# A change to a kernel

A Trainium2 kernel in raw Bass. Each change is traced through the code before it is run; then its result is given, and at the end why.

## The inputs

From the reference program:

~~~python
kernel_name = 'mk_seq_preln_d1_jaxref_r4_89ed1e'
_drawn_inputs = setup_inputs
def setup_inputs(seed: int=0):
    np.random.seed(seed)
    _w = jnp.asarray
    def _L0_attn_setup():
        import jax, jax.numpy as jnp
        import numpy as np
        ALPHA = 1.2
        A = 1.0
        BANDWIDTH = 1.0
        D_INTRINSIC = 2
        SPHERE_RADIUS = 1.0
        NUM_HEADS = 16
        HIDDEN = 256
        HEAD_DIM = HIDDEN // NUM_HEADS
        EPS = 1e-07
        def _l2norm(t):
            n = jnp.sqrt(jnp.sum(t * t, axis=-1, keepdims=True))
            return t / jnp.maximum(n, 1e-12)
        key = jax.random.key(seed)
        k1, k2, k3, k4, k5 = jax.random.split(key, 5)
        B, S = (2, 512)
        scale = 0.02
        return {'x': jax.random.normal(k1, (B, S, HIDDEN), dtype=jnp.float32), 'w_qkv': jax.random.normal(k2, (3 * HIDDEN, HIDDEN), dtype=jnp.float32) * scale, 'b_qkv': jnp.zeros((3 * HIDDEN,), dtype=jnp.float32), 'w_out': jax.random.normal(k3, (HIDDEN, HIDDEN), dtype=jnp.float32) * scale, 'b_out': jnp.zeros((HIDDEN,), dtype=jnp.float32)}
    _L0_attn_in = _L0_attn_setup()
    def _L0_ffn_setup():
        import jax, jax.numpy as jnp
        import numpy as np
        TOP_K = 2
        key = jax.random.key(seed)
        ks = jax.random.split(key, 8)
        B, S, D = (2, 512, 256)
        N_r, N_s = (16, 2)
        u = jax.random.normal(ks[0], (B, S, D), dtype=jnp.float32)
        centroids = jax.random.normal(ks[1], (N_r, D), dtype=jnp.float32)
        expert_biases = jnp.zeros((N_r,), dtype=jnp.float32)
        Wr = jax.random.normal(ks[2], (N_r, D, D), dtype=jnp.float32) * (1.0 / np.sqrt(D))
        br = jax.random.normal(ks[3], (N_r, D), dtype=jnp.float32) * 0.01
        Ws = jax.random.normal(ks[4], (N_s, D, D), dtype=jnp.float32) * (1.0 / np.sqrt(D))
        bs = jax.random.normal(ks[5], (N_s, D), dtype=jnp.float32) * 0.01
        return {'u': u, 'centroids': centroids, 'expert_biases': expert_biases, 'Wr': Wr, 'br': br, 'Ws': Ws, 'bs': bs}
    _L0_ffn_in = _L0_ffn_setup()
    _d = {'L0_attn_x': _L0_attn_in['x'], 'L0_attn_w_qkv': _L0_attn_in['w_qkv'], 'L0_attn_b_qkv': _L0_attn_in['b_qkv'], 'L0_attn_w_out': _L0_attn_in['w_out'], 'L0_attn_b_out': _L0_attn_in['b_out'], 'L0_ffn_centroids': _L0_ffn_in['centroids'], 'L0_ffn_expert_biases': _L0_ffn_in['expert_biases'], 'L0_ffn_Wr': _L0_ffn_in['Wr'], 'L0_ffn_br': _L0_ffn_in['br'], 'L0_ffn_Ws': _L0_ffn_in['Ws'], 'L0_ffn_bs': _L0_ffn_in['bs']}
    _x0 = _d['L0_attn_x']
    _d['L0_attn_x'] = jax.random.normal(jax.random.fold_in(jax.random.key(seed), 1), (2, 2048, 256), dtype=_x0.dtype)
    del _x0
    return _d
def setup_inputs(seed=0):
    import zlib
    import numpy as np
    out = dict(_drawn_inputs(seed))
    spreads = {'L0_attn_b_qkv': (0.0, 0.1),
     'L0_attn_b_out': (0.0, 0.1),
     'L0_ffn_expert_biases': (0.0, 0.8)}
    factors = {'L0_attn_w_qkv': 8.0, 'L0_ffn_br': 8.0, 'L0_ffn_bs': 8.0}
    for name, (base, spread) in spreads.items():
        noise = np.random.default_rng([zlib.crc32(name.encode()), seed]).standard_normal(out[name].shape)
        drawn = base * np.exp(spread * noise) if base else spread * noise
        out[name] = jnp.asarray(drawn.astype(out[name].dtype))
    for name, factor in factors.items():
        out[name] = (out[name] * factor).astype(out[name].dtype)
    return out
~~~

## The kernel

This version passes the check below. Parts that the changes do not touch are left out, as marked.

~~~python
import concourse.bass as bass
from concourse import mybir
from contextlib import ExitStack
def pre_ln_arccos_attention_moe_kernel(nc, x, w_qkv, b_qkv, w_out, b_out, centroids, expert_biases,
# ... lines 5 to 10 stand in the diff
    B, S, D = x.shape
    P = 128
    HD = 16
    H = D // HD
    NH = B * H
    KT = S // P
    BT = KT // 2
    NB = 2 * NH
    KC = D // P
    NR = Wr.shape[0]
    NS = Ws.shape[0]
    G = 4
    NG = B * S // (G * P)
    GPB = NG // B
# ... lines 25 to 27 left out
    POWER = -2.0 - 1.2
    LN_EPS = 1e-5
    TINY = 1e-12
    x_rows = x.rearrange("b s d -> (b s) d")
    out_rows = out.rearrange("b s d -> (b s) d")
# ... lines 33 to 38 stand in the diff
    expert_w = nc.dram_tensor("expert_w", (NC, P, KC, 2 * D), fp32, kind="Internal").ap()
    ctx = ExitStack()
    with ctx:
# ... lines 42 to 45 left out
        def sem(name):
            return ctx.enter_context(nc.semaphore(name))
        X = sb("X", [P, 2, BT, S], fp32)
        V = sb("V", [P, NH, KT, HD], fp32)
        stacks = sb("stacks", [P, 2, 2, S], bf16)
        vp = sb("vp", [P, BT, 32], fp32)
        ncol = sb("ncol", [P, BT], fp32)
# ... lines 53 to 59 stand in the diff
        order = sb("order", [P, NR], fp32)
        rows2 = sb("rows2", [P, 2, D], fp32)
# ... lines 62 to 64 left out
        small2 = sb("small2", [P, 256], fp32)
        ident = sb("ident", [P, P], fp32)
        identb = sb("identb", [P, P], bf16)
# ... lines 68 to 71 left out
        def carve(dims, dt=fp32, parts=P):
            n = 1
            for d in dims:
                n *= d
            words = n if dt == fp32 else n // 2
            v = flat[0:parts, at[0]:at[0] + words]
            at[0] += words
            assert at[0] <= 2 * BT * S
            if dt != fp32:
                v = v.bitcast(dt)
            if len(dims) == 1:
                return v
            names = "abcd"[:len(dims)]
            return v.rearrange("p (" + " ".join(names) + ") -> p " + " ".join(names),
                               **{m: d for m, d in zip(names, dims)})
# ... lines 87 to 93 stand in the diff
        xin = [carve([G, D]) for _ in range(2)]
        xn = [carve([G, D]) for _ in range(2)]
        xn_t = [carve([KC, GT]) for _ in range(2)]
        sq = [carve([2 * D]) for _ in range(2)]
# ... lines 98 to 119 left out
        b_in = sem("b_in")
        bias_ok = sem("bias_ok")
# ... lines 122 to 146 left out
        parts_out = [sem(f"parts_out{m}") for m in range(2)]
# ... lines 148 to 150 left out
        def wait(engine, semaphore, value):
            if not isinstance(value, int) or value > 0:
                engine.wait_ge(semaphore, value)
        held = sem("held")
# ... lines 155 to 162 stand in the diff
            bank = banks[i % 2]
            if i < 6:
                return w_t[:, :, i * P:(i + 1) * P], bank[:, 0:KC * P].rearrange("p (k n) -> p k n", k=KC)
            if i == 6:
                return wo_t[:, :, :], bank.rearrange("p (k n) -> p k n", k=KC)
            return cen_t[:, :, :], bank[:, 0:KC * NR].rearrange("p (k n) -> p k n", k=KC)
        def on(stage, k, j):
            if real(k, j):
                stage(k, j)
# ... lines 172 to 183 stand in the diff
                for _ in range(times):
                    sp.dma_start(stacks[row:row + HD, 0, buf, :],
# ... lines 186 to 195 stand in the diff
            for c in range(4):
                for p in range(3):
                    dst = qk_parts[c // 2, p, bass.ds((k // (GPB // 2)) * H + c % 2 * 8, 8), :,
                                   bass.ds((k % (GPB // 2)) * 2 * GT + m * GT, GT)]
                    sp.dma_start(dst, parts_t[m][:, p * 4 + c, :]).then_inc(parts_out[m], 16)
        with nc.Block() as block:
            @block.gpsimd
            def _(pool):
# ... lines 204 to 214 left out
                nc.gpsimd.memset(vp[:, :, :], 0.0).then_inc(made, 1)
                pool.wait_ge(made, 7)
                for m in (ident, identb):
                    nc.gpsimd.affine_select(out=m[:, :], in_=m[:, :], compare_op=ALU.not_equal, fill=1.0,
                                            base=0, pattern=[[-1, P]], channel_multiplier=1).then_inc(made, 1)
                nc.gpsimd.memset(vp[:, :, 17:18], 1.0).then_inc(made, 1)
# ... lines 221 to 226 stand in the diff
                    wait(pool, low_ok, t - 1)
                    nc.gpsimd.tensor_tensor(rest[j % 2], qn[j % 2], parts[j % 4][:, 0, :],
                                            ALU.subtract).then_inc(rest_ok, 1)
# ... lines 230 to 237 left out
                def slot(k, j):
                    if j % G == 0 and real(k, j + 2 * G):
                        next_rows(k, j // G + 2)
                    on(remainder, k, j - 1)
                    on(low, k, j - 2)
                slots(pool, slot)
            @block.sync
            def _(sp):
                for m in range(2):
# ... lines 247 to 253 stand in the diff
                    sp.dma_start(dst, src).then_inc(e_in, 16)
# ... lines 255 to 268 stand in the diff
                    act.wait_ge(w_ps, i + 1)
                    dst, src = weight_piece(i)
                    nc.scalar.activation(dst, src, ACT.Copy).then_inc(w_sb[0], 1)
# ... lines 272 to 305 left out
                def slot(k, j):
                    on(evacuate, k, j - 4)
                    on(squares, k, j)
                    on(norms, k, j)
                    on(high, k, j - 1)
                    on(middle, k, j - 2)
                    if j % G == G - 1 and real(k, j + G + 1):
                        deviations(k, j // G + 2)
                    if j % G == 2 and real(k, j + G - 2):
                        copies(k, j // G + 1)
# ... lines 316 to 320 left out
            def _(dve):
# ... lines 322 to 378 left out
                def slot(k, j):
                    on(biased, k, j)
                    on(evacuate, k, j - 4)
                    on(sums, k, j)
                    q = j % G
                    if q < 2 and real(k, j + G - q):
                        centre(k, j // G + 1, q * G // 2, (q + 1) * G // 2)
# ... lines 386 to 398 stand in the diff
                    nc.vector.tensor_copy(dst, src).then_inc(w_sb[1], 1)
# ... lines 400 to 405 left out
            def _(pe):
# ... lines 407 to 458 left out
                def slot(k, j):
                    on(parts_rows, k, j - 4)
                    on(project, k, j)
                    if j % G == 2 and real(k, j + G - 2):
                        rows_t(k, j // G + 1)
                rows_t(0, 0)
                slots(pe, slot)
                pe.wait_ge(b3_in, 48)
        nc.disable_value_cache = True
        ps_sum = banks[0]
# ... lines 469 to 474 stand in the diff
        first_act = sem("first_act")
# ... lines 476 to 479 left out
        sums_ok = sem("sums_ok")
        atan_ok = sem("atan_ok")
        log2_ok = sem("log2_ok")
        score_ok = sem("score_ok")
        nc_ok = sem("nc_ok")
        vp_ok = sem("vp_ok")
# ... lines 486 to 489 left out
        LAST = NB // 4 - 1
        SIDE = (LAST + 1) // 2
# ... lines 492 to 507 left out
        def small(*dims):
# ... lines 509 to 511 left out
            v = small2[:, cut[0]:cut[0] + n]
            cut[0] += n
            return v.rearrange("p (a d) -> p a d", a=2) if dims else v
        s_stat, s_mean = small(6), small(2)
# ... lines 516 to 521 stand in the diff
        en_in = sem("en_in")
        en_sum = sem("en_sum")
# ... lines 524 to 550 left out
        LOG_PIECES = ((0, 4), (4, 8))
        HALF_PIECES = ((0, 2), (2, 4), (4, 6), (6, 8))
# ... lines 553 to 558 stand in the diff
        scl = carve([256])
        raw = carve([KC, GT])
# ... lines 561 to 592 left out
        ps_y, ps_u, ps_l, ps_g = banks[3], banks[4], banks[5], banks[6]
        ps_l = ps_l[:, 0:NR]
# ... lines 595 to 621 left out
        def clips(n, i):
            if isinstance(n, int) and n == 1:
                return PER * ((BT if i < EARLY else 2 * BT) + i + 1)
            return n * 2 * BT * PER + PER * (i + 1)
        def mults(n, i):
            if isinstance(n, int) and n == 0:
# ... lines 628 to 640 stand in the diff
            for m in range(4):
                emit(SIDE, m, "tail")
            with engine.Fori(SIDE + 1, LAST) as k:
                for m in range(4):
                    emit(k, m, "tail")
            for m in range(4):
                emit(LAST, m, "tail")
        def expert(k, m):
# ... lines 649 to 654 stand in the diff
            return isinstance(k, int) and 4 * k + m == NB - 1
        with nc.Block() as block:
            @block.sync
            def _(sp):
# ... lines 659 to 703 left out
                def side_after(k, m):
                    side_chunks(k, m)
                    if m == 3:
# ... lines 707 to 712 stand in the diff
                        side_before(k, m)
                    if beside == "weights":
                        if isinstance(k, int) and k == 0:
                            for e, dst in enumerate((e_nat[:, :, :], e_other)):
                                sp.dma_start(dst, Ws[e].rearrange("(c p) d -> p c d", p=P)).then_inc(en_in, 16)
# ... lines 718 to 723 stand in the diff
                        for c in range(NC):
                            sp.dma_start(we_t[c], expert_w[c, :, :, 0:D if c == NC - 1 else 2 * D]).then_inc(t_in, 16)
                        for dst, row in sum_rows:
                            for own, q in sum_halves:
                                sp.dma_start(dst[own:own + 4 * (H - 1), :],
                                             head_out[H:NH - 1, :, row, q].rearrange("h j s -> (h j) s")).then_inc(t_sums, 16)
# ... lines 730 to 752 left out
                    if beside == "weights":
                        hold(sp, et_ok, expert(k, m) + 1)
                        if isinstance(k, int) and k == 0:
                            dst = expert_w[NC - 1, :, :, 0:D]
                        else:
# ... lines 758 to 768 stand in the diff
                def cosines(dst, m, i, q0, n):
                    buf = m // 2 % 2
                    keys = (m % 2 * BT + i) * P
# ... lines 772 to 806 left out
                def side_work(k, m):
                    t2 = k - SIDE
                    if m == 0:
                        pe.wait_ge(side_attn, t2 + 1)
                        for h in range(2):
                            dst = ps_misc[:, h * D:(h + 1) * D]
# ... lines 813 to 819 stand in the diff
                        for h in range(2):
                            for c in range(KC):
                                mm = nc.tensor.transpose(ps_misc[:, (h * KC + c) * P:(h * KC + c + 1) * P],
                                                         side_u[:, h, c * P:(c + 1) * P], ident[:, :])
                        mm.then_inc(side_u_ps, 1)
                        pe.wait_ge(side_ut, t2 + 1)
                        for h in range(2):
# ... lines 827 to 833 stand in the diff
                        for h in range(2):
                            mm = nc.tensor.transpose(ps_misc[0:NX, h * P:(h + 1) * P], gate2[:, h, :], ident[:, :])
# ... lines 836 to 841 stand in the diff
                    else:
                        pe.wait_ge(en_in, (expert(k, m) + 2) * 16)
                    for kc in range(KC):
                        for oc in range(KC):
                            mm = nc.tensor.transpose(ps_misc[:, (kc * KC + oc) * P:(kc * KC + oc + 1) * P],
                                                     e_nat[:, oc, kc * P:(kc + 1) * P], ident[:, :])
                    mm.then_inc(et_ps, 1)
                def emit(k, m, beside):
# ... lines 850 to 866 left out
                    if beside == "tail" and not starts(k, m) and not ends(k, m):
                        side_work(k, m)
# ... lines 869 to 874 stand in the diff
                        side_chunk(k, c, h)
                    if beside == "weights":
                        weights(k, m)
# ... lines 878 to 890 left out
            def _(dve):
# ... lines 892 to 899 left out
                def mult(k, m, i):
                    n = 4 * k + m
                    first = mults(n, i) - PER
                    for piece, (a, b) in enumerate(HALF_PIECES):
                        if i == a:
                            dve.wait_ge(half_ok, n * len(HALF_PIECES) + piece + 1)
                    for j in range(PER):
# ... lines 907 to 925 stand in the diff
                def link(ins):
                    steps[0] = steps[0] + 1
                    ins.then_inc(side_step, 1)
# ... lines 929 to 999 left out
                def side_work(k, m):
                    if m == 0:
                        side_residual(k)
                    if m == 1:
# ... lines 1004 to 1009 stand in the diff
                        dve.wait_ge(en_in, 32)
                        nc.vector.tensor_tensor(e_nat[:, :, :], e_nat[:, :, :], e_other, ALU.add).then_inc(en_sum, 1)
                    dve.wait_ge(et_ps, expert(k, m) + 1)
                    wait(dve, et_out, expert(k, m) * 16)
                    nc.vector.tensor_scalar(e_t, ps_misc.rearrange("p (k n) -> p k n", k=KC),
                                            1.0 / NS if shared else 1.0, None, ALU.mult).then_inc(et_ok, 1)
                def emit(k, m, beside):
                    todo = halves(m) if beside == "tail" else []
                    if ends(k, m):
                        for c, h in todo:
# ... lines 1020 to 1026 stand in the diff
                    if m % 2 == 1:
                        head = 2 * k + m // 2
                        dve.wait_ge(sum_ps, (head + 1) * KT)
                        wait(dve, head_stored, head * 16)
                        nc.vector.tensor_copy(evac[:, :], ps_sum).then_inc(sum_ok, 1)
                    if beside == "tail" and not starts(k, m):
                        if m == 0:
                            steps[0] = SCALE_STEPS + (k - SIDE) * PAIR_STEPS
                        side_work(k, m)
# ... lines 1036 to 1044 stand in the diff
                        side_gather(k, c, h)
                    if beside == "weights":
                        weights(k, m)
# ... lines 1048 to 1063 left out
            def _(pool):
                def square(k, m, i):
                    pool.wait_ge(cos_ok, clips(4 * k + m, i))
                    own = X[:, m % 2, i, :]
                    nc.gpsimd.tensor_tensor(own, own, own, ALU.mult).then_inc(square_ok, 1)
                def emit(k, m, beside):
# ... lines 1070 to 1075 stand in the diff
                    nc.gpsimd.tensor_tensor(own, own, own, ALU.mult).then_inc(first_pool, 1)
                for i in range(BT):
# ... lines 1078 to 1080 left out
            def _(act):
# ... lines 1082 to 1089 left out
                def halves(k, m):
# ... lines 1091 to 1095 left out
                    for a, b in HALF_PIECES:
                        own = tiles(m, a, b)
                        nc.scalar.activation(own, own, ACT.Sigmoid, scale=-0.5).then_inc(half_ok, 1)
                def angles(k, m):
                    n = 4 * k + m
                    for a, b in ATAN_PIECES:
# ... lines 1102 to 1108 stand in the diff
                    own = tiles(m, 0, BT)
                    nc.scalar.activation(own, own, ACT.Ln, bias=theta_c, scale=-2.0).then_inc(log2_ok, 1)
                    act.wait_ge(log2_ok, n + 1)
                    if ends(k, m):
                        act.wait_ge(vp_ok, n * len(EXP_PIECES))
                        for a, b in LAST_PIECES:
                            for i in range(a, b):
                                own = X[:, m % 2, i, :]
                                ins = nc.scalar.activation(own, own, ACT.Exp, scale=POWER, accum_out=ncol[:, i:i + 1])
# ... lines 1118 to 1127 stand in the diff
                        act.wait_ge(side_log, k - SIDE + 1)
                        nc.scalar.activation(s_inv, s_log, ACT.Exp, scale=-0.5).then_inc(side_inv, 1)
                    if beside == "tail" and m == 2:
                        act.wait_ge(side_l_ok, k - SIDE + 1)
                        nc.scalar.activation(s_exp, s_exp, ACT.Exp).then_inc(side_exp, 1)
                    if has(k, m + 1):
                        logs(k, m + 1)
                        halves(k, m + 1)
                        angles(k, m + 1)
                def first_square(i):
                    act.wait_ge(cos_ok, clips(0, i))
                    own = X[:, 0, i, :]
                    nc.scalar.activation(own, own, ACT.Square).then_inc(first_act, 1)
                def first_logs(i):
                    if i in POOL_FIRST:
                        act.wait_ge(first_pool, POOL_FIRST.index(i) + 1)
                    else:
# ... lines 1145 to 1150 stand in the diff
                first_square(2)
# ... lines 1152 to 1170 left out
        l_ps = sem("l_ps")
# ... lines 1172 to 1187 left out
        with nc.Block() as block:
# ... lines 1189 to 1246 left out
                def emit(k):
                    last = isinstance(k, int) and k == GPB - 1
                    if not last:
                        hold(sp, attn_ok, k * G + G)
                        load_sums(k + 1)
                        load_scales(k + 1)
                    for j in range(G):
                        if j == G - 2 and not last:
                            hold(sp, x1_ok, (k + 1) * G)
                            load_x(k + 1)
                        store(k, j)
                blocks(sp, emit)
            @block.tensor
            def _(pe):
# ... lines 1261 to 1277 left out
                def u_rows(k, j):
# ... lines 1279 to 1281 left out
                    for c in range(KC):
                        mm = nc.tensor.transpose(ps_u[:, c * P:(c + 1) * P], u[:, c * P:(c + 1) * P], ident[:, :])
                    mm.then_inc(u_ps, 1)
                def logits(k, j):
                    t = k * G + j
                    pe.wait_ge(ut_ok, t + 1)
# ... lines 1288 to 1294 stand in the diff
                    wait(pe, gt_ok, t)
                    nc.tensor.transpose(ps_gt[0:6 * NX, 0:P], gate_p[j % 2].rearrange("p a e -> p (a e)"),
                                        identb[:, :]).then_inc(g_ps, 1)
                def experts(k, j, c):
                    wait(pe, e_ok, (k * G + j) * STEPS + (-4, -2, -1, 2, 4, 6, 8, 10, 12)[c])
# ... lines 1300 to 1313 left out
                def emit(k):
                    for j in range(G):
                        nk, nj = (k, j + 1) if j < G - 1 else (k + 1, 0)
                        more = not final(k, j)
                        if more:
                            y(nk, nj)
                        for c in range(3):
                            experts(k, j, c)
                        if isinstance(k, int) and k == 0 and j == 0:
                            gates(0, 0)
                        if more:
                            u_rows(nk, nj)
                        for c in range(3, 5):
                            experts(k, j, c)
                        if more:
                            logits(nk, nj)
                        for c in range(5, 9):
                            experts(k, j, c)
                        if more:
                            gates(nk, nj)
# ... lines 1334 to 1356 left out
                def emit(k):
                    for j in range(G):
                        if not final(k, j):
                            tile(*((k, j + 1) if j < G - 1 else (k + 1, 0)))
# ... lines 1361 to 1462 left out
                def emit(k):
                    if not isinstance(k, int) or k:
                        count[0] = start + k * per[0]
                    for j in range(G):
                        nk, nj = (k, j + 1) if j < G - 1 else (k + 1, 0)
                        more = not final(k, j)
                        if more:
                            residual(nk, nj)
                        gather(k, j, 0)
                        gather(k, j, 1)
                        if more:
                            centred(nk, nj)
                        gather(k, j, 2)
                        gather(k, j, 3)
                        gather(k, j, 4)
                        if more:
                            highest(nk, nj)
                        gather(k, j, 5)
                        if more:
                            choose(nk, nj)
                        for c in range(6, 9):
                            gather(k, j, c)
                        if not (isinstance(k, int) and k == GPB - 1) and j < G - 1:
                            scaled(k + 1, j)
                            if j == G - 2:
                                scaled(k + 1, j + 1)
                    if isinstance(k, int) and k == 0:
                        per[0] = count[0] - start
# ... lines 1491 to 1511 left out
~~~

## The check

Each version is built for the chip and then run in the instruction-level simulator with its race detector on. The run must end, and the outputs must be finite and agree with the reference within bounds. A version can fail by a data race, a semaphore race, a deadlock, NaN or inf, wrong values, a read of memory that it has not written, or a refusal by the build. The simulator fills memory that was never written with NaN and refuses most reads of bytes that still belong to an earlier tile.

## Change 1, to the kernel above

~~~diff
--- before.py
+++ after.py
@@ -5,6 +5,7 @@
                                        Wr, br, Ws, bs, out):
     fp32 = mybir.dt.float32
     bf16 = mybir.dt.bfloat16
+    i32 = mybir.dt.int32
     ALU = mybir.AluOpType
     ACT = mybir.ActivationFunctionType
     AX = mybir.AxisListType
@@ -33,6 +34,7 @@
     qk_parts = nc.dram_tensor("qk_parts", (2, 3, NH, HD, S), bf16, kind="Internal").ap()
     head_out = nc.dram_tensor("head_out", (NH, 4, 32, 512), fp32, kind="Internal").ap()
     row_scale = nc.dram_tensor("row_scale", (NH, 4, 512), fp32, kind="Internal").ap()
+    v_park = nc.dram_tensor("v_park", (KT, P, D), fp32, kind="Internal").ap()
     NE = NR + 1
     NC = (NE + 1) // 2
     NX = NR + NS
@@ -53,7 +55,7 @@
         evac = sb("evac", [P, 512], fp32)
         wo_t = sb("wo_t", [P, KC, D], fp32)
         cen_t = sb("cen_t", [P, KC, NR], fp32)
-        NBIAS = D + NR
+        NBIAS = 4 * D + NR
         bias3 = sb("bias3", [3, NBIAS], bf16)
         ones3 = sb("ones3", [3, P], bf16)
         be_rows = sb("be_rows", [NX, D], fp32)
@@ -87,7 +89,8 @@
         psum = pb("psum", [P, 8, 512], fp32)
         banks = [psum[:, i, :] for i in range(8)]
         w_nat = carve([6, D])
-        w_t = carve([KC, 3 * D])
+        late = V[:, NH // 2:NH, :, :].rearrange("p a b c -> p (a b c)")
+        w_t = late[:, 0:KC * 3 * D].rearrange("p (k n) -> p k n", k=KC)
         bias_b = carve([3 * D])
         bias_row = carve([NBIAS], parts=1)
         bias_part = [carve([NBIAS], bf16, parts=1) for _ in range(3)]
@@ -155,8 +158,9 @@
         def hold(engine, semaphore, value):
             engine.wait_ge(semaphore, value)
             engine.sem_inc(held, 1)
-        TURNS = NG // 2
-        NT = NG * G
+        TURNS = GPB // 2
+        NT = GPB * G
+        assert TURNS == 2
         def real(k, j):
             return not isinstance(k, int) or 0 <= 2 * G * k + j < NT
         def weight_piece(i):
@@ -172,12 +176,9 @@
         def slots(engine, slot):
             for j in range(2 * G):
                 slot(0, j)
-            with engine.Fori(1, TURNS - 1) as k:
-                for j in range(2 * G):
-                    slot(k, j)
             for j in range(2 * G + 4):
                 slot(TURNS - 1, j)
-        def load_stacks(sp, k, h):
+        def load_queries(sp, k, h):
             head, buf = 2 * k + h, h % 2
             row = 0
             for part, times in ((0, 3), (1, 3), (2, 2)):
@@ -186,10 +187,15 @@
                                  qk_parts[0, part, bass.ds(head, 1), :, :].rearrange("o d s -> (o d) s")
                                  ).then_inc(stack_in, 16)
                     row += HD
+        def load_keys(sp, k, h):
+            head, buf = 2 * k + h, h % 2
             for row, n in ((0, 3), (3, 3), (6, 2)):
                 sp.dma_start(stacks[row * HD:(row + n) * HD, 1, buf, :],
                              qk_parts[1, 0:n, bass.ds(head, 1), :, :].rearrange("p o d s -> (p o) d s")
                              ).then_inc(stack_in, 16)
+        def load_stacks(sp, k, h):
+            load_queries(sp, k, h)
+            load_keys(sp, k, h)
         def store_parts(sp, k, m):
             hold(sp, pt0_ok, (2 * k + m) * G + G)
             hold(sp, pt1_ok, (2 * k + m) * G + G)
@@ -221,6 +227,13 @@
                 for e in range(NR):
                     nc.gpsimd.memset(order[:, e:e + 1], float(NR - e)).then_inc(made, 1)
                 nc.gpsimd.memset(gate2[:, :, NR:NX], 1.0 / NS).then_inc(made, 1)
+                pool.wait_ge(b_in, 48)
+                for i in range(3):
+                    nc.gpsimd.tensor_copy(bias_part[i], bias_row).then_inc(bias_ok, 1)
+                    pool.wait_ge(bias_ok, 2 * i + 1)
+                    if i < 2:
+                        nc.gpsimd.tensor_tensor(bias_row, bias_row, bias_part[i], ALU.subtract).then_inc(bias_ok, 1)
+                        pool.wait_ge(bias_ok, 2 * i + 2)
                 def remainder(k, j):
                     t = 2 * G * k + j
                     pool.wait_ge(hi_ok, t + 1)
@@ -247,7 +260,7 @@
                     sp.sem_inc(parts_out[m], 1)
                 sp.dma_start(w_nat, w_qkv.rearrange("(c p) d -> p c d", p=P)).then_inc(w_in, 16)
                 sp.dma_start(bias_b, b_qkv.rearrange("(a n) -> a n", a=1).broadcast_to([P, 3 * D])).then_inc(bb_in, 16)
-                for a, b, src in ((0, D, b_out), (D, NBIAS, expert_biases)):
+                for a, b, src in ((0, 3 * D, b_qkv), (3 * D, 4 * D, b_out), (4 * D, NBIAS, expert_biases)):
                     sp.dma_start(bias_row[:, a:b], src.rearrange("(a n) -> a n", a=1)).then_inc(b_in, 16)
                 for dst, src in ((wo_nat, w_out.rearrange("(c p) d -> p c d", p=P)), (cen_nat, centroids),
                                  (be_rows[0:NR, :], br), (be_rows[NR:NX, :], bs)):
@@ -255,14 +268,8 @@
                 sp.wait_ge(bias_ok, 5)
                 for i in range(3):
                     sp.dma_start(bias3[i:i + 1, :], bias_part[i]).then_inc(b3_in, 16)
-                half = TURNS // 2
-                for g in range(NG - 1):
+                for g in range(GPB - 1):
                     store_parts(sp, g // 2, g % 2)
-                    if g == 2 * half:
-                        for m in range(2):
-                            sp.wait_ge(parts_out[m], half * 192 + 1)
-                        for h in range(2):
-                            load_stacks(sp, 0, h)
             @block.scalar
             def _(act):
                 for i in range(0, 8, 2):
@@ -386,13 +393,6 @@
                     if q >= 2 and real(k, j + 2 * G - q):
                         statistics(k, j // G + 2, (q - 2) * G // 2, (q - 1) * G // 2)
                     on(unit, k, j)
-                dve.wait_ge(b_in, 32)
-                for i in range(3):
-                    nc.vector.tensor_copy(bias_part[i], bias_row).then_inc(bias_ok, 1)
-                    dve.wait_ge(bias_ok, 2 * i + 1)
-                    if i < 2:
-                        nc.vector.tensor_tensor(bias_row, bias_row, bias_part[i], ALU.subtract).then_inc(bias_ok, 1)
-                        dve.wait_ge(bias_ok, 2 * i + 2)
                 for i in range(1, 8, 2):
                     dve.wait_ge(w_ps, i + 1)
                     dst, src = weight_piece(i)
@@ -469,6 +469,33 @@
         CW = 1024
         PER = S // CW
         ps_cos = [psum[:, 1 + 2 * b:3 + 2 * b, :].rearrange("p a b -> p (a b)") for b in range(2)]
+        first = KC * 3 * D
+        tk_x = late[:, first:first + D]
+        tk_xt = late[:, first + D:first + 2 * D].rearrange("p (k n) -> p k n", k=KC)
+        tk_qk = late[:, first + 2 * D:first + 4 * D]
+        tk_rest = late[:, first + 4 * D:first + 6 * D]
+        tk_parts = late[:, first + 6 * D:first + 9 * D].bitcast(bf16).rearrange("p (a n) -> p a n", a=3)
+        tk_rows = late[:, first + 6 * D:first + 9 * D].bitcast(bf16).rearrange("p (a n) -> p a n", a=12)
+        tk_v = late[:, first + 9 * D:first + 10 * D]
+        assert first + 10 * D == NH // 2 * KT * HD
+        late_v = late.rearrange("p (t h d) -> p t h d", t=KT, h=H)
+        ps_tv = banks[5]
+        ps_tqk = banks[6]
+        tk_in = sem("tk_in")
+        tk_xn = sem("tk_xn")
+        tk_xt_ps = sem("tk_xt_ps")
+        tk_xt_ok = sem("tk_xt_ok")
+        tk_ps = sem("tk_ps")
+        tk_raw = sem("tk_raw")
+        tk_sq = sem("tk_sq")
+        tk_low = sem("tk_low")
+        tk_pt_ps = sem("tk_pt_ps")
+        tk_pt_ok = sem("tk_pt_ok")
+        tk_v_out = sem("tk_v_out")
+        tk_out = sem("tk_out")
+        tk_step = sem("tk_step")
+        v_in = sem("v_in")
+        TOKENS = KT
         cos_ps = sem("cos_ps")
         cos_ok = sem("cos_ok")
         square_ok = sem("square_ok")
@@ -516,6 +543,10 @@
         s_log, s_inv, s_tmp = small(), small(), small()
         s_top, s_sum, s_max = small(), small(), small()
         s_exp, s_eq, s_first, s_left = small(NR), small(NR), small(NR), small(NR)
+        NQ = 2 * H + 1
+        tk_stat, tk_mean = small2[:, 0:6], small2[:, 6:8]
+        tk_sum, tk_inv, tk_tmp = (small2[:, 8 + i * NQ:8 + (i + 1) * NQ] for i in range(3))
+        MAGIC = float(0x5f3759df)
         CHUNKS = {2: (0, 4), 3: (4, NC)}
         def halves(m):
             return [(c, h) for c in range(*CHUNKS.get(m, (0, 0))) for h in range(2)]
@@ -553,6 +584,8 @@
         ATAN_PIECES = ((0, 4), (4, 6), (6, 8))
         EXP_PIECES = ((0, 4), (4, 8))
         LAST_PIECES = ((0, 4), (4, 7), (7, 8))
+        def summed(m, beside, piece):
+            return beside == "tail" and m in (0, 3) and piece == 1
         at[0] = (KC * NC * 2 - KC) * D
         den = carve([256])
         nrow = carve([256])
@@ -628,13 +661,15 @@
                 return PER * (BT + EARLY + i + 1)
             return n * 2 * BT * PER + PER * (BT + i + 1)
         WEIGHTS = 1 + NR // 4
-        assert NS == 2 and NR % 4 == 0 and WEIGHTS < SIDE
+        assert NS == 2 and NR % 4 == 0 and WEIGHTS < SIDE and NR == TOKENS
         def periods(engine, emit):
             for m in range(4):
                 emit(0, m, "weights" if m == 3 else "")
-            with engine.Fori(1, WEIGHTS) as k:
+            with engine.Fori(1, WEIGHTS - 1) as k:
                 for m in range(4):
                     emit(k, m, "weights")
+            for m in range(4):
+                emit(WEIGHTS - 1, m, "weights")
             with engine.Fori(WEIGHTS, SIDE) as k:
                 for m in range(4):
                     emit(k, m, "")
@@ -649,6 +684,10 @@
             return 0 if isinstance(k, int) and k == 0 else 4 * (k - 1) + m + 1
         def has(k, m):
             return not (isinstance(k, int) and 4 * k + m >= NB)
+        def new_token(k, m):
+            return not (isinstance(k, int) and (expert(k, m) >= TOKENS or (k == 0 and m < 3)))
+        def old_token(k, m):
+            return not (isinstance(k, int) and k == 0)
         def starts(k, m):
             return isinstance(k, int) and k == SIDE and m == 0
         def ends(k, m):
@@ -707,6 +746,25 @@
                         for c in range(3):
                             side_chunk(k + 1, c)
                         side_store(k)
+                def load_token(t):
+                    sp.dma_start(tk_x, x_rows[bass.ds((KT + t) * P, P), :]).then_inc(tk_in, 16)
+                def token_after(k, m):
+                    t = expert(k, m)
+                    if old_token(k, m):
+                        hold(sp, tk_pt_ok, t * 2)
+                        for c in range(4):
+                            for p in range(3):
+                                sp.dma_start(qk_parts[c // 2, p, H + c % 2 * 8:H + c % 2 * 8 + 8, :, bass.ds((t - 1) * P, P)],
+                                             tk_rows[:, p * 4 + c, :]).then_inc(tk_out, 16)
+                    if new_token(k, m):
+                        hold(sp, tk_raw, t * 2 + 2)
+                        sp.dma_start(v_park[bass.ds(t, 1), :, :].rearrange("o p d -> (o p) d"), tk_v).then_inc(tk_v_out, 16)
+                        if not (isinstance(k, int) and t == TOKENS - 1):
+                            load_token(t + 1)
+                    else:
+                        sp.wait_ge(tk_out, TOKENS * 192)
+                        sp.wait_ge(tk_v_out, TOKENS * 16)
+                        sp.dma_start(late_v.rearrange("p t h d -> p t (h d)"), v_park.rearrange("t p d -> p t d")).then_inc(v_in, 16)
                 def emit(k, m, beside):
                     n = 4 * k + m
                     if beside == "tail":
@@ -718,6 +776,8 @@
                         else:
                             sp.dma_start(e_nat[:, :, :], Wr[bass.ds(4 * (k - 1) + m, 1), :, :].rearrange(
                                 "o (c p) d -> p (o c) d", p=P)).then_inc(en_in, 16)
+                    if beside == "weights" and not old_token(k, m) and new_token(k, m):
+                        load_token(0)
                     if ends(k, m):
                         sp.wait_ge(sum_ps, (NB - 1) * BT)
                         side_chunks(k, m)
@@ -758,11 +818,15 @@
                             dst = expert_w[bass.ds(2 * (k - 1) + m // 2, 1), :, :, m % 2 * D:(m % 2 + 1) * D].rearrange(
                                 "o p k n -> (o p) k n")
                         sp.dma_start(dst, e_t).then_inc(et_out, 16)
+                    if beside == "weights":
+                        token_after(k, m)
                     if beside == "tail" and not ends(k, m):
                         side_after(k, m)
                 store_parts(sp, TURNS - 1, 1)
                 for m in range(2):
                     sp.wait_ge(parts_out[m], TURNS * 192 + 1)
+                load_queries(sp, 0, 0)
+                load_stacks(sp, 0, 1)
                 periods(sp, emit)
             @block.tensor
             def _(pe):
@@ -813,7 +877,7 @@
                             for c in range(KC):
                                 nc.tensor.matmul(dst, side_raw[:, c, h * P:(h + 1) * P], wo_t[:, c, :],
                                                  start=(c == 0), stop=False)
-                            mm = nc.tensor.matmul(dst, ones3[:, :], bias3[:, 0:D], start=False, stop=True)
+                            mm = nc.tensor.matmul(dst, ones3[:, :], bias3[:, 3 * D:4 * D], start=False, stop=True)
                         mm.then_inc(side_y, 1)
                     if m == 1:
                         pe.wait_ge(side_u_ok, (t2 + 1) * 2)
@@ -827,7 +891,7 @@
                             dst = ps_misc[:, h * NR:(h + 1) * NR]
                             for c in range(KC):
                                 nc.tensor.matmul(dst, u2_t[:, h, c, :], cen_t[:, c, :], start=(c == 0), stop=False)
-                            mm = nc.tensor.matmul(dst, ones3[:, :], bias3[:, D:NBIAS], start=False, stop=True)
+                            mm = nc.tensor.matmul(dst, ones3[:, :], bias3[:, 4 * D:NBIAS], start=False, stop=True)
                         mm.then_inc(side_l_ps, 1)
                     if m == 2:
                         pe.wait_ge(side_gate, t2 + 1)
@@ -836,6 +900,32 @@
                         mm.then_inc(side_g_ps, 1)
                     if m == 3:
                         pe.wait_ge(side_gt, t2 + 1)
+                def token_rows(k, m):
+                    t = expert(k, m)
+                    if old_token(k, m):
+                        pe.wait_ge(tk_low, t)
+                        for half, dst in enumerate((ps_tqk.bitcast(bf16), ps_tv[:, D:2 * D].bitcast(bf16))):
+                            for b in range(8 * half, 8 + 4 * half):
+                                mm = nc.tensor.transpose(dst[:, (b - 8 * half) * P:(b - 8 * half + 1) * P],
+                                                         tk_parts[:, b // 4, b % 4 * P:(b % 4 + 1) * P], identb[:, :])
+                            mm.then_inc(tk_pt_ps, 1)
+                    if new_token(k, m):
+                        pe.wait_ge(tk_xn, t + 1)
+                        for c in range(KC):
+                            mm = nc.tensor.transpose(ps_tv[:, c * P:(c + 1) * P], tk_x[:, c * P:(c + 1) * P], ident[:, :])
+                        mm.then_inc(tk_xt_ps, 1)
+                def token_project(k, m):
+                    t = expert(k, m)
+                    if not new_token(k, m):
+                        return
+                    pe.wait_ge(tk_xt_ok, t + 1)
+                    if old_token(k, m):
+                        pe.wait_ge(tk_pt_ok, t * 2)
+                    for dst, a, b in ((ps_tqk, 0, 2 * D), (ps_tv[:, D:2 * D], 2 * D, 3 * D)):
+                        for c in range(KC):
+                            nc.tensor.matmul(dst, tk_xt[:, c, :], w_t[:, c, a:b], start=(c == 0), stop=False)
+                        mm = nc.tensor.matmul(dst, ones3[:, :], bias3[:, a:b], start=False, stop=True)
+                    mm.then_inc(tk_ps, 1)
                 def weights(k, m):
                     if isinstance(k, int) and k == 0:
                         pe.wait_ge(en_sum, 1)
@@ -869,6 +959,10 @@
                     for i in range(BT):
                         if i and has(k, m + 2):
                             clip(k, m + 2, i)
+                        if beside == "weights" and i == 1:
+                            token_rows(k, m)
+                        if beside == "weights" and i == 4:
+                            token_project(k, m)
                         for c, h in todo[i:i + 1]:
                             side_chunk(k, c, h)
                     for c, h in todo[BT:]:
@@ -907,19 +1001,26 @@
                         dve.wait_ge(cos_ps, first + j + 1)
                         part = X[:, m % 2, i, j * CW:(j + 1) * CW]
                         nc.vector.tensor_tensor(part, ps_cos[j % 2], part, ALU.mult).then_inc(cos_ok, 1)
-                def values(k, m, piece):
+                def values(k, m, piece, beside):
                     n = 4 * k + m
                     a, b = (LAST_PIECES if ends(k, m) else EXP_PIECES)[piece]
                     dve.wait_ge(score_ok, n * len(EXP_PIECES) + piece + 1)
-                    if not ends(k, m):
+                    if not ends(k, m) and summed(m, beside, piece):
+                        dve.sem_inc(sums_ok, 1)
+                    elif not ends(k, m):
                         nc.vector.reduce_sum(ncol[:, a:b], X[:, m % 2, a:b, :], AX.X).then_inc(sums_ok, 1)
                         dve.wait_ge(sums_ok, n * len(EXP_PIECES) + piece + 1)
                     wait(dve, sum_ps, (n - 1) * BT + b)
                     nc.vector.reciprocal(vp[:, a:b, HD:HD + 1].rearrange("p t o -> p (t o)"), ncol[:, a:b]).then_inc(nc_ok, 1)
                     dve.wait_ge(nc_ok, n * len(EXP_PIECES) + piece + 1)
-                    nc.vector.tensor_tensor(vp[:, a:b, 0:HD],
-                                            V[:, bass.ds(2 * k + m // 2, 1), m % 2 * BT + a:m % 2 * BT + b, :].rearrange(
-                                                "p o t d -> p (o t) d"),
+                    if beside == "tail":
+                        dve.wait_ge(v_in, 16)
+                        own_v = late_v[:, m % 2 * BT + a:m % 2 * BT + b, bass.ds(2 * (k - SIDE) + m // 2, 1), :].rearrange(
+                            "p t o d -> p t (o d)")
+                    else:
+                        own_v = V[:, bass.ds(2 * k + m // 2, 1), m % 2 * BT + a:m % 2 * BT + b, :].rearrange(
+                            "p o t d -> p (o t) d")
+                    nc.vector.tensor_tensor(vp[:, a:b, 0:HD], own_v,
                                             vp[:, a:b, HD:HD + 1].broadcast_to([P, b - a, HD]), ALU.mult).then_inc(vp_ok, 1)
                 SCALE_STEPS, PAIR_STEPS = 1, 24
                 steps = [0]
@@ -1004,6 +1105,66 @@
                         side_normal(k)
                     if m == 2:
                         side_choose(k)
+                TOKEN_STEPS = 19
+                taken = [0]
+                def tie(ins):
+                    taken[0] = taken[0] + 1
+                    ins.then_inc(tk_step, 1)
+                    dve.wait_ge(tk_step, taken[0])
+                def token_norms(k, m):
+                    t = expert(k, m)
+                    before, now = old_token(k, m), new_token(k, m)
+                    taken[0] = t * TOKEN_STEPS
+                    if now:
+                        dve.wait_ge(tk_in, (t + 1) * 16)
+                        tie(nc.vector.bn_stats(tk_stat, tk_x))
+                        tie(nc.vector.bn_aggr(tk_mean, tk_stat))
+                        tie(nc.vector.tensor_scalar(tk_sum[:, 2 * H:NQ], tk_mean[:, 1:2], LN_EPS, None, ALU.add))
+                    if before:
+                        dve.wait_ge(tk_sq, t)
+                        tie(nc.vector.reduce_sum(tk_sum[:, 0:2 * H], tk_rest.rearrange("p (h d) -> p h d", d=HD), AX.X))
+                    a, b = 0 if before else 2 * H, NQ if now else 2 * H
+                    own, inv, tmp = tk_sum[:, a:b], tk_inv[:, a:b], tk_tmp[:, a:b]
+                    tie(nc.vector.tensor_scalar_max(own, own, TINY * TINY))
+                    tie(nc.vector.tensor_single_scalar(tmp.bitcast(i32), own.bitcast(i32), 1, ALU.logical_shift_right))
+                    tie(nc.vector.tensor_scalar(inv.bitcast(i32), tmp.bitcast(i32), -1.0, MAGIC, ALU.mult, ALU.add))
+                    for _ in range(4):
+                        tie(nc.vector.tensor_tensor(tmp, inv, inv, ALU.mult))
+                        tie(nc.vector.tensor_tensor(tmp, tmp, own, ALU.mult))
+                        tie(nc.vector.tensor_scalar(tmp, tmp, -0.5, 1.5, ALU.mult, ALU.add))
+                        tie(nc.vector.tensor_tensor(inv, inv, tmp, ALU.mult))
+                    if before:
+                        tie(nc.vector.tensor_tensor(tk_qk.rearrange("p (h d) -> p h d", d=HD),
+                                                    tk_qk.rearrange("p (h d) -> p h d", d=HD),
+                                                    tk_inv[:, 0:2 * H].unsqueeze(2).broadcast_to([P, 2 * H, HD]), ALU.mult))
+                        wait(dve, tk_out, (t - 1) * 192)
+                        tie(nc.vector.tensor_copy(tk_parts[:, 0, :], tk_qk))
+                        tie(nc.vector.tensor_tensor(tk_rest, tk_qk, tk_parts[:, 0, :], ALU.subtract))
+                        tie(nc.vector.tensor_copy(tk_parts[:, 1, :], tk_rest))
+                        nc.vector.tensor_tensor(tk_parts[:, 2, :], tk_rest, tk_parts[:, 1, :], ALU.subtract).then_inc(tk_low, 1)
+                    if now:
+                        nc.vector.tensor_scalar(tk_x, tk_x, tk_mean[:, 0:1], tk_inv[:, 2 * H:NQ], ALU.subtract,
+                                                ALU.mult).then_inc(tk_xn, 1)
+                def token_rows(k, m):
+                    t = expert(k, m)
+                    if old_token(k, m):
+                        dve.wait_ge(tk_pt_ps, t * 2)
+                        for half, src in enumerate((ps_tqk.bitcast(bf16), ps_tv[:, D:2 * D].bitcast(bf16))):
+                            n = 8 - 4 * half
+                            nc.vector.tensor_copy(tk_rows[:, 8 * half:8 * half + n, :],
+                                                  src.rearrange("p (c n) -> p c n", c=n)).then_inc(tk_pt_ok, 1)
+                    if new_token(k, m):
+                        dve.wait_ge(tk_xt_ps, t + 1)
+                        nc.vector.tensor_copy(tk_xt, ps_tv[:, 0:D].rearrange("p (k n) -> p k n", k=KC)).then_inc(tk_xt_ok, 1)
+                def token_raw(k, m):
+                    t = expert(k, m)
+                    if not new_token(k, m):
+                        return
+                    dve.wait_ge(tk_ps, t + 1)
+                    wait(dve, tk_low, t)
+                    nc.vector.tensor_copy(tk_qk, ps_tqk).then_inc(tk_raw, 1)
+                    wait(dve, tk_v_out, t * 16)
+                    nc.vector.tensor_copy(tk_v, ps_tv[:, D:2 * D]).then_inc(tk_raw, 1)
                 def weights(k, m):
                     shared = isinstance(k, int) and k == 0
                     if shared:
@@ -1020,7 +1181,7 @@
                             side_gather(k, c, h)
                         todo = []
                     for piece in range(len(LAST_PIECES if ends(k, m) else EXP_PIECES)):
-                        values(k, m, piece)
+                        values(k, m, piece, beside)
                     if has(k, m + 1):
                         for i in range(BT):
                             mult(k, m + 1, i)
@@ -1036,9 +1197,15 @@
                     if starts(k, m):
                         side_scales()
                         assert steps[0] == SCALE_STEPS
+                    if beside == "weights":
+                        token_norms(k, m)
                     for i in range(BT):
                         if has(k, m + 2):
                             clip(k, m + 2, i)
+                        if beside == "weights" and i == 2:
+                            token_rows(k, m)
+                        if beside == "weights" and i == 5:
+                            token_raw(k, m)
                         for c, h in todo[i:i + 1]:
                             side_gather(k, c, h)
                     for c, h in todo[BT:]:
@@ -1070,6 +1237,10 @@
                     if has(k, m + 2):
                         for i in range(BT):
                             square(k, m + 2, i)
+                    if beside == "weights" and new_token(k, m):
+                        t = expert(k, m)
+                        pool.wait_ge(tk_raw, t * 2 + 1)
+                        nc.gpsimd.tensor_tensor(tk_rest, tk_qk, tk_qk, ALU.mult).then_inc(tk_sq, 1)
                 for i in POOL_FIRST:
                     pool.wait_ge(cos_ok, clips(0, i))
                     own = X[:, 0, i, :]
@@ -1102,7 +1273,7 @@
                         act.wait_ge(cos_ok, mults(n, b - 1))
                         own = tiles(m, a, b)
                         nc.scalar.activation(own, own, ACT.Arctan).then_inc(atan_ok, 1)
-                def scores(k, m):
+                def scores(k, m, beside):
                     n = 4 * k + m
                     nc.scalar.preload_act_table_set("natural_log_exp_and_others")
                     act.wait_ge(atan_ok, (n + 1) * len(ATAN_PIECES))
@@ -1118,10 +1289,17 @@
                             ins.then_inc(score_ok, 1)
                         return
                     for piece, (a, b) in enumerate(EXP_PIECES):
+                        if summed(m, beside, piece):
+                            act.wait_ge(vp_ok, n * len(EXP_PIECES))
+                            for i in range(a, b):
+                                own = X[:, m % 2, i, :]
+                                ins = nc.scalar.activation(own, own, ACT.Exp, scale=POWER, accum_out=ncol[:, i:i + 1])
+                            ins.then_inc(score_ok, 1)
+                            continue
                         own = tiles(m, a, b)
                         nc.scalar.activation(own, own, ACT.Exp, scale=POWER).then_inc(score_ok, 1)
                 def emit(k, m, beside):
-                    scores(k, m)
+                    scores(k, m, beside)
                     if beside == "tail" and m == 1:
                         act.wait_ge(side_var, (k - SIDE + 1) * 2)
                         nc.scalar.activation(s_log, s_mean[:, :, 1], ACT.Ln, bias=eps_c).then_inc(side_log, 1)
@@ -1145,6 +1323,9 @@
                         act.wait_ge(first_act, i + 1 - len([j for j in POOL_FIRST if j < i]))
                     own = X[:, 0, i, :]
                     nc.scalar.activation(own, own, ACT.Ln, bias=one_c, scale=-1.0).then_inc(first_log, 1)
+                for m in range(2):
+                    act.wait_ge(parts_out[m], TURNS * 192 + 1)
+                load_keys(act, 0, 0)
                 nc.scalar.preload_act_table_set("natural_log_exp_and_others")
                 first_square(0)
                 first_logs(0)
@@ -1288,7 +1469,7 @@
                     wait(pe, exp_ok, t)
                     for c in range(KC):
                         nc.tensor.matmul(ps_l, u_t[j % 2][:, c, :], cen_t[:, c, :], start=(c == 0), stop=False)
-                    nc.tensor.matmul(ps_l, ones3[:, :], bias3[:, D:NBIAS], start=False, stop=True).then_inc(l_ps, 1)
+                    nc.tensor.matmul(ps_l, ones3[:, :], bias3[:, 4 * D:NBIAS], start=False, stop=True).then_inc(l_ps, 1)
                 def gates(k, j):
                     t = k * G + j
                     pe.wait_ge(part_ok, 4 * t + 4)
~~~

### Trace

1. Hunks in order.
- `i32`, DRAM `v_park`, and `NBIAS = 4 * D + NR` = 1040 (widths of `bias3`, `bias_row`, `bias_part`).
- `w_t` moves into `late`, the upper half of `V`.
- `TURNS = GPB // 2` = 2, `NT` = 16; the phase-one `Fori` goes; `load_stacks` splits into `load_queries` and `load_keys`.
- The bias split moves from DVE to Pool (`b_in`, `bias_ok`); early stack loads go from phase one.
- Token views in `late`, banks 5 and 6, the `tk_*` semaphores and `v_in`; scratch in `small2`.
- `periods` peels the last weights turn; `new_token` and `old_token` are added.
- SP `token_after`, PE `token_rows`/`token_project`, bias column shifts.
- DVE `values` (`late_v`), `token_norms`, `token_rows`, `token_raw`; a Pool square; ACT `accum_out` pieces and `load_keys`.

2. Sizes. H=16, KT=16, HD=16, so `late` has 16·16·16 = 4096 words. `w_t` takes 2·768 = 1536 and the ten D-sized pieces take 2560, which sum to 4096, as the assert says. `tk_parts` and `tk_rows` are the same 768 words: 1536 bf16 as 3×512 or 12×128. The carve total includes left-out lines and cannot be formed; the printed growth is 768 + 3·384 − 1536 = 384 words.

3. Bias split on Pool. Three loads give `b_in` 48 and `pool.wait_ge(b_in, 48)` takes all of them. The increments run 1 to 5 with waits 1, 2, 3, 4, 5, and `sp.wait_ge(bias_ok, 5)` is met at the last copy. All operands are in SBUF, legal for Pool. The waits that went with the removed DVE block moved too. Closed.

4. Phase-one counts. GPB=4, so `for g in range(GPB - 1)` stores g=0, 1, 2 and phase two stores (1,1). Each `parts_out[m]` gets 1 + 2·192 = 385, which is `TURNS * 192 + 1`. Both SP and the new ACT wait are met.

5. Is `stack_in` still sound with keys of head 0 issued from ACT while SP issues queries of head 0 and all of head 1? The total is 22 loads, or 352. If PE asked only for 176 before head 0, other loads could meet it. That wait is in left-out lines, so the question stays open and carries no weight.

6. Token numbering. `expert(0,3)` = 0, `expert(1,0)` = 1, `expert(4,3)` = 16. At t=0 only new work runs, at t=1..15 both, at t=16 only old work. `load_token(0)` gives `tk_in` 16; DVE waits (t+1)·16. SP reloads `tk_x` after `tk_raw` 2t+2, which follows `tk_ps`, which follows the PE transposes of `tk_x`. Closed.

7. Aliasing of `tk_parts` and `tk_rows`. DVE overwrites with rows only after `dve.wait_ge(tk_pt_ps, t * 2)`, when both transpose groups have finished reading. The next `tk_parts` write waits `tk_out` (t−1)·192, twelve loads of 16 per token. Closed. The Pool square writes `tk_rest` after `tk_raw` 2t+1, which follows DVE's `wait(dve, tk_low, t)`. Closed.

8. Can the interleave deadlock? DVE runs `token_norms` before its clips; PE waits for `tk_low` and `tk_xn` at i=1; DVE waits `tk_pt_ps` and `tk_xt_ps` at i=2; PE projects at i=4; DVE reads at i=5. Each wait points to work issued earlier in the other queue. SP's `token_after` waits only for DVE work of that same emit. No cycle appears in the printed lines.

9. The step counter in `token_norms`. `tie` does `taken[0] + 1`, increments `tk_step` by 1 and waits for `taken[0]`. The start is `taken[0] = t * TOKEN_STEPS` with `TOKEN_STEPS = 19`. Does one call make 19 ties?
 - `now`: bn_stats, bn_aggr, add of LN_EPS: 3.
 - `before`: reduce_sum: 1.
 - common: max, shift, magic: 3.
 - `for _ in range(4)` of four ties: 16.
 - `before` tail: multiply, copy, subtract, copy: 4. The two closing instructions increment `tk_low` and `tk_xn` instead.
 So t=0 makes 3+3+16 = 22, t=1..15 make 27, and t=16 makes 24.

10. Trips by number. At t=0, `taken` runs 1 to 22 and every wait is exact; `tk_step` ends at 22. At t=1 the start is 19: bn_stats raises `tk_step` to 23 but the wait is for 20, already true. bn_aggr raises it to 24 with a wait for 21, also already true. At t=2 the start is 38 while the semaphore has 22+27 = 49. A middle trip, t=8, starts at 152 against 22+7·27 = 211. The last, t=16, starts at 304 against 22+15·27 = 427. The waits fall behind, so nothing hangs, but they cease to order anything.

11. What do those waits protect? At t=1, `nc.vector.bn_aggr(tk_mean, tk_stat)` reads `tk_stat`, just written by bn_stats, and the add reads `tk_mean`. Each Newton step reads the preceding `tmp`. The Trainium skill's Vector page says that DRAIN does not make a same-engine read-after-write safe, and that a semaphore or an intervening op is needed. Here producer and consumer are adjacent and the wait between them is satisfied by older increments. Does another wait cover them? `tk_sq` and `tk_in` come before or concern other producers. None covers them. This is a data race from k=1, m=0, on every schedule.

12. Bank 5. At t=1 PE transposes the last four blocks into `ps_tv[:, D:2 * D]`, increments `tk_pt_ps`, waits `tk_xn` t+1 (set in `token_norms`, before DVE's copies), and then transposes `tk_x` into `ps_tv[:, 0:D]`. DVE, after `tk_pt_ps` 2t, copies bank 6 and then reads `ps_tv[:, D:2 * D]` in bank 5. PE does not wait for `tk_pt_ok` before those transposes; that wait is only in `token_project`. A PE write and a DVE read of one bank and the same quadrants therefore need another order (the skill's PSUM page says that disjoint columns still collide), and DVE's clip at i=2 gives it: its `cos_ps` waits are met only by products that PE issues after those transposes.

13. Remaining places. `v_park` is reloaded into `late_v` only after `tk_out` 16·192 and `tk_v_out` 16·16; `w_t` was last read by the projection of t=15, before `tk_raw` 32. `values` in the tail waits `v_in` 16. ACT's `accum_out` pieces wait `vp_ok` before writing `ncol`, and DVE then waits `score_ok`. `bias3` columns agree: q/k/v at 0:3D, `b_out` at 3D:4D, expert biases from 4D.

14. Weighing. The earliest certain fault is `TOKEN_STEPS = 19` against 22 and 27 real ties: from the second token the chained DVE statistics run with waits already met. The accesses of those statistics are unordered. The open `stack_in` point cannot be judged. The forecast is a data race, reported first on the small DVE scratch at token 1.

Verdict before the run: it fails with a data race (chance of passing: 4 in 100).

### Result

The version failed with a data race.

~~~text
RaceCondition: Single-core race (core 0)
READ(small2) without proper synchronization with prior op WRITE(small2) which is DVE instruction #421, but this READ is only synchronized with DVE instructions through #418.
Prior Instruction I-14514 : DVE BNStats wait:S[tk_in]>=R[DVE_tmp_14511] out=[dt.float32@small2_set:[[256, 128], [1, 6]]] in=[dt.float32@V_set+5632:[[8192, 128], [1, 256]]]  update:S[tk_step]++1
Current Instruction I-14526 : DVE BNStatsAggregate wait:S[tk_step]>=R[DVE_tmp_14523] out=[dt.float32@small2_set+6:[[256, 128], [1, 2]]] in=[dt.float32@small2_set:[[256, 128], [1, 6]]]  update:S[tk_step]++1
~~~

## Trying a fix

Steps 9 to 11 found it. The prior BNStats I-14514 writes `tk_stat` in small2; I-14526 reads it behind a `tk_step` wait based on 19, so #421 is uncovered, with sync only through #418. The true base is 22 + 27·(t−1). A PE wait for `tk_pt_ok` is added before the `tk_x` transposes of step 12 too.

~~~diff
--- before.py
+++ after.py
@@ -912,4 +912,6 @@
                     if new_token(k, m):
                         pe.wait_ge(tk_xn, t + 1)
+                        if old_token(k, m):
+                            pe.wait_ge(tk_pt_ok, t * 2)
                         for c in range(KC):
                             mm = nc.tensor.transpose(ps_tv[:, c * P:(c + 1) * P], tk_x[:, c * P:(c + 1) * P], ident[:, :])
@@ -1106,5 +1108,5 @@
                     if m == 2:
                         side_choose(k)
-                TOKEN_STEPS = 19
+                FIRST_STEPS, TOKEN_STEPS = 22, 27
                 taken = [0]
                 def tie(ins):
@@ -1115,5 +1117,5 @@
                     t = expert(k, m)
                     before, now = old_token(k, m), new_token(k, m)
-                    taken[0] = t * TOKEN_STEPS
+                    taken[0] = FIRST_STEPS + (t - 1) * TOKEN_STEPS if before else 0
                     if now:
                         dve.wait_ge(tk_in, (t + 1) * 16)
~~~

Token 0 ends at 22, each middle token adds 27, and token 16 adds 24, so every `tie` wait names its own increment. The new PE wait needs DVE's row copies, which wait only for earlier PE transposes and clips, so no cycle is expected. An overcount would hang. The open `stack_in` counting and left-out lines may still hide a second fault, which keeps the odds moderate. Chance of passing: 77 in 100.

The patched version deadlocked.

~~~text
DeadlockException: Deadlock detected!
simulate(): machine quiescent with 12 timeline(s) still parked — deadlock:
  Core 0: DVE waits for PE, PE waits for DVE.
  The program has branches, so an instruction said to be still to come may never run.
  Core 0: DVE is stuck at I-14929 (TensorScalarPtr, kernel.py:994): cos_ps (Sem154) is 196 and must be >= 197. PE I-4293 (Matmult, kernel.py:836) adds 1 on each pass of its loop, and PE is stuck in that loop at I-4703; 719 more instructions would add to it.
  Core 0: PE is stuck at I-4703 (Matmult, kernel.py:917): tk_pt_ok (Sem149) is 0 and must be >= 2. DVE I-14953 (TensorCopy, kernel.py:1156) would add 1, but comes 4 instructions after I-14929, where DVE is stuck; 15 more instructions would add to it.
[cut]
~~~

### A second try, on top of the first

The small2 race is gone, so the first cause held; the deadlock was made by the first try's added bank 5 wait. In the emit of k=1, m=0, PE runs clip 1 and then stops in `token_rows` for `tk_pt_ok` 2. That clip took `cos_ps` to 192 + 2·2 = 196. DVE calls its own `token_rows` at i=2, after `clip(k, m + 2, 2)`, whose first `cos_ps` wait is for 197. PE issues that product only in its own i=2, so the engines wait for each other. The row copies have to come before any product that PE issues after its wait. Calling DVE `token_rows` at i=1, after clip 1, supplies that and keeps bank 5 ordered. The message is cut after the PE line.

~~~diff
--- before.py
+++ after.py
@@ -1205,5 +1205,5 @@
                         if has(k, m + 2):
                             clip(k, m + 2, i)
-                        if beside == "weights" and i == 2:
+                        if beside == "weights" and i == 1:
                             token_rows(k, m)
                         if beside == "weights" and i == 5:
~~~

DVE had already passed clip 1, so it now reaches the row copies with PE's block transposes issued. They raise `tk_pt_ok` to 2, PE transposes `tk_x`, DVE copies `tk_xt`, and clip 2 follows on both engines. At i=4 and i=5 the order stays as before. No count changes. What remains is later code not yet reached, above all the token stores, the tail's `late_v`, and left-out waits on `stack_in`. Chance of passing: 77 in 100.

The patched version passed the check.

The run confirms the counter and the moved row copies; the patched version was not run on a chip. It cures the race. The bank 5 wait makes the `tk_x` transposes wait for the row copies. `token_project`'s `tk_pt_ok` wait is now redundant. The first forecast's "wait only for earlier PE transposes and clips" was false: clip 2 came later on PE.

## Why change 1 failed

The rule starts from the Trainium skill's Vector page, where DRAIN does not make a same-engine read-after-write safe: such a read needs a wait that cannot be met before the write has completed, or an explicit drain. A wait that older increments already meet is neither. Before the change `token_norms` did not exist, so there was nothing here to protect. The change starts the count at 19 per token, where the ties number 22 and then 27.

A chip would likely be harmed (inferred, not run): that page reports stale reads between adjacent Vector ops without a semaphore.

The trace in hindsight. The forecast was right. Steps 9 and 10 decided it, and their counts of ties, starts and semaphore values all recount.

Step 8 is false where it says SP "waits only for DVE work of that same emit": the last token also waits `tk_out` and `tk_v_out`, SP's own DMAs. Step 11's "Each Newton step reads the preceding `tmp`" fails for the first of the four, which reads `inv`. Step 10's "they cease to order anything" goes too far for t=1 to 3: at t=1 the waits lag by 3 ties, so only 20, 21 and 22 are already met, and the fourth asks for 23, which orders `bn_stats` but not the op just before. Step 7's "twelve loads" are stores from `tk_rows` to `qk_parts`; its count of 192 holds.

Step 12's bank 5 accesses are ordered in the printed order: DVE's row copies follow its clip 2, whose `cos_ps` waits need products that PE issues after the `tk_x` transposes. No run shown reported a collision there. Step 5 rested on left-out lines; the pass shows only that the simulator accepts the split loads.

To carry over. When a chained step counter starts from an iteration number times a constant, count the increments of the first, middle and last iterations separately: too small a constant gives waits that older increments meet, and they do not order the op just before them.
